# A change to a kernel

A Trainium2 kernel in Tile for eight cores. Each change is traced through the code before it is run; then its result is given, and at the end why.

## The inputs

From the reference program:

~~~python
kernel_name = 'mk_hybrid_d1_jaxref_r8_85cd35'
~~~

The reference program's inputs, by name, type and shape, before any split over the cores:

~~~text
L0_attn_a_x: bfloat16 [2, 2048, 128]
L0_attn_a_Wqkv: bfloat16 [384, 128]
L0_attn_a_Wproj: bfloat16 [128, 128]
L0_attn_a_bproj: bfloat16 [128]
L0_attn_b_W_pe: bfloat16 [8, 62]
L0_attn_b_b_pe: bfloat16 [62]
L0_attn_b_stt_energy: bfloat16 [1, 16, 1, 31]
L0_attn_b_W_fc: bfloat16 [128, 128]
L0_attn_b_gamma: bfloat16 [128]
L0_attn_b_beta: bfloat16 [128]
L0_ffn_ln_gamma: bfloat16 [128]
L0_ffn_ln_beta: bfloat16 [128]
L0_ffn_router_w: bfloat16 [8, 128]
L0_ffn_w12: bfloat16 [8, 1024, 128]
L0_ffn_w3: bfloat16 [8, 128, 512]
~~~

## The kernel

This version passes the check below. Parts that the changes do not touch are left out, as marked.

~~~python
from contextlib import ExitStack, contextmanager
import concourse.bass as bass
from concourse import mybir
from concourse.libnrt import PhysicalAddress, get_dma_mask_from_physical
from concourse.masks import make_identity
from concourse.replica_groups import logical_to_physical_core_id
BF = mybir.dt.bfloat16
F32 = mybir.dt.float32
I32 = mybir.dt.int32
U32 = mybir.dt.uint32
AF = mybir.ActivationFunctionType
ALU = mybir.AluOpType
AX = mybir.AxisListType
ET = mybir.EngineType
ALL = [list(range(8))]
NT = 4
CAP = 1280.0
def input_shard_spec():
    return {
        "L0_attn_a_x": ("core_a", ("core_b", "hbm"), None),
        "L0_ffn_w12": (None, ("core_a", "core_b", "hbm"), None),
        "L0_ffn_w3": (None, ("core_a", "core_b", "hbm"), None),
    }
def kernel(tc, ins, outs):
    nc = tc.nc
    ins = {k: v[:] for k, v in ins.items()}
    V, S, G, T = nc.vector, nc.scalar, nc.gpsimd, nc.tensor
    def flat(ap):
        return ap.rearrange("p a b -> p (a b)")
    @contextmanager
    def after(*engines):
        with ExitStack() as st:
            for e in engines:
                prev = next((i for i in reversed(nc.cur_bb.bb.instructions) if i.engine == e), None)
                if prev is not None:
                    st.enter_context(tc.issue_after(prev))
            yield
    @contextmanager
    def ordered(*engines):
        bb = nc.cur_bb
        last = bb.bb.instructions[-1]
        yield
        assert nc.cur_bb is bb
        traced = bb.bb.instructions
        start = next(k for k in reversed(range(len(traced))) if traced[k] is last) + 1
        prev = {}
        for i in traced[start:]:
            if i.engine in engines:
                if i.engine in prev:
                    tc.add_manual_dep(i, prev[i.engine].name, mybir.DependencyInfo(mybir.DependencyClass.NoSync, mybir.DependencyReason.DATA), reason="ordered")
                prev[i.engine] = i
    STRICT = (ET.PE, ET.DVE, ET.Activation)
    with (
        tc.sbuf_pool(name="const", bufs=1) as cp,
        tc.sbuf_pool(name="work", bufs=2) as wp,
        tc.sbuf_pool(name="one", bufs=1) as op,
        tc.tile_pool(name="dram", bufs=1, space=bass.MemoryType.DRAM) as dp,
        ExitStack() as psum,
    ):
        banks = [psum.enter_context(tc.psum_pool(name=f"bank{i}", bufs=1, reuse_waits="tile")) for i in range(8)]
        class Rot:
            def __init__(self, *idx):
                self.idx, self.k = idx, 0
            def tile(self, shape, dtype, name, tag=None):
                p = banks[self.idx[self.k % len(self.idx)]]
                self.k += 1
                return p.tile(shape, dtype, name=name, tag="bank")
        xb = cp.tile([128, NT, 128], BF, name="xb")
        nc.sync.dma_start(out=xb[:].rearrange("p (a b) c -> p a (b c)", b=2), in_=ins["L0_attn_a_x"].rearrange("o (a p b) c -> p (o a) (b c)", p=128, b=2))
        wq_raw = cp.tile([128, 3, 128], BF, name="wq_raw")
        nc.scalar.dma_start(out=wq_raw[:], in_=ins["L0_attn_a_Wqkv"].rearrange("(j e) c -> e j c", e=128))
        w12_raw = cp.tile([128, 8, 128], BF, name="w12_raw")
        nc.sync.dma_start(out=w12_raw[:], in_=ins["L0_ffn_w12"].rearrange("e f d -> f e d"))
        w3_raw = cp.tile([128, 512], BF, name="w3_raw")
        nc.scalar.dma_start(out=w3_raw[:], in_=ins["L0_ffn_w3"].rearrange("e d f -> (e d) f"))
        wp_raw = cp.tile([128, 128], BF, name="wp_raw")
        nc.sync.dma_start(out=wp_raw[:], in_=ins["L0_attn_a_Wproj"])
        bproj_row = cp.tile([1, 128], BF, name="bproj_row")
        nc.sync.dma_start(out=bproj_row[:], in_=ins["L0_attn_a_bproj"].unsqueeze(0))
        ident = cp.tile([128, 128], BF, name="ident")
        make_identity(nc, ident[:])
        eps = cp.tile([128, 3], F32, name="eps")
        for i, v in enumerate((1e-5, 1e-10, 1e-6)):
            V.memset(eps[:, i : i + 1], v)
        ones = cp.tile([128, 128], BF, name="ones")
        V.memset(ones[:], 1.0)
        maskh = cp.tile([128, 16], BF, name="maskh")
        G.memset(maskh[:], 1.0)
        G.affine_select(out=maskh[:], in_=maskh[:], pattern=[[-8, 16]], compare_op=ALU.is_ge, fill=0.0, base=0, channel_multiplier=1)
        G.affine_select(out=maskh[:], in_=maskh[:], pattern=[[8, 16]], compare_op=ALU.is_ge, fill=0.0, base=7, channel_multiplier=-1)
        mask8 = cp.tile([128, 16, 8], BF, name="mask8")
        G.tensor_copy(mask8[:], maskh[:].unsqueeze(2).broadcast_to([128, 16, 8]))
        pid = G.partition_id()
        i8 = cp.tile([128, 8], I32, name="i8")
        G.iota(i8[:], pattern=[[1, 8]], base=0, channel_multiplier=0)
        r8 = cp.tile([128, 8], F32, name="r8")
        G.tensor_copy(r8[:], i8[:])
        i84 = cp.tile([128, 2, 4], I32, name="i84")
        G.iota(i84[:], pattern=[[0, 2], [1, 4]], base=0, channel_multiplier=0)
        q8 = cp.tile([128, 8], F32, name="q8")
        G.tensor_copy(q8[:], flat(i84[:]))
        pidf = cp.tile([128, 1], F32, name="pidf")
        G.tensor_copy(pidf[:], r8[:, bass.ds(pid, 1)])
        qf = cp.tile([128, 1], F32, name="qf")
        G.tensor_copy(qf[:], q8[:, bass.ds(pid, 1)])
        b4f = cp.tile([128, 1], F32, name="b4f")
        G.tensor_tensor(b4f[:], pidf[:], qf[:], ALU.subtract)
        b4e = cp.tile([128, 1], F32, name="b4e")
        G.tensor_scalar(b4e[:], b4f[:], 4.0, None, ALU.add)
        ge4 = cp.tile([128, 8], F32, name="ge4")
        G.tensor_scalar(ge4[:], r8[:], b4f[:], None, ALU.is_ge)
        sel_bt = cp.tile([128, 8], F32, name="sel_bt")
        G.tensor_scalar(sel_bt[:], r8[:], b4e[:], None, ALU.is_lt)
        G.tensor_tensor(sel_bt[:], sel_bt[:], ge4[:], ALU.mult)
        def stat_tiles(nm):
            return (
                op.tile([128, NT, 6], F32, name=nm + "st"),
                op.tile([128, NT, 2], F32, name=nm + "mv"),
                op.tile([128, NT], F32, name=nm + "rs"),
            )
        def stat(s, xt, n):
            V.bn_stats(s[0][:, n, :], xt[:, n, :])
            V.bn_aggr(s[1][:, n, :], s[0][:, n, :])
        def rstd(s, mul, which, a=0, b=NT):
            S.activation(s[2][:, a:b], s[1][:, a:b, 1], AF.Abs_reciprocal_sqrt, bias=eps[:, which : which + 1], scale=mul)
        def preload(func, after):
            d = wp.tile([128, 1], F32, name="dummy")
            S.activation(d[:], after, func)
        def norm(out, xt, s, n, eng=None):
            (eng or V).tensor_scalar(out, xt, s[1][:, n, 0:1], s[2][:, n : n + 1], ALU.subtract, ALU.mult)
        def late_consts(c):
            tri2 = c["tri2"] = cp.tile([128, 2, 256], BF, name="tri2")
            for b in range(2):
                G.affine_select(out=tri2[:, b, :].rearrange("p (u v) -> p u v", u=2), in_=ones[:].unsqueeze(1).broadcast_to([128, 2, 128]), pattern=[[128, 2], [1, 128]], compare_op=ALU.is_ge, fill=0.0, base=-b, channel_multiplier=-2)
            pm1f = cp.tile([128, 1], F32, name="pm1f")
            G.tensor_scalar(pm1f[:], pidf[:], -1.0, None, ALU.add)
            selp = c["selp"] = cp.tile([128, 2, 8], F32, name="selp")
# ... lines 138 to 141 left out
            base_s = cp.tile([128, 1], F32, name="base_s")
            G.tensor_scalar(base_s[:], qf[:], 512.0, None, ALU.mult)
            iu = cp.tile([128, 5], I32, name="iu")
            G.iota(iu[:], pattern=[[128, 5]], base=-29, channel_multiplier=1)
            cntf = cp.tile([128, 5], F32, name="cntf")
            G.tensor_scalar(cntf[:], iu[:], base_s[:], None, ALU.add)
            posm = cp.tile([128, 1], F32, name="posm")
            G.tensor_scalar(posm[:], cntf[:, 0:1], 0.5, None, ALU.is_gt)
            G.tensor_scalar(cntf[:, 0:1], cntf[:, 0:1], 1.0, None, ALU.max)
            c["cntf"], c["posm"] = cntf, posm
            c["invc"] = cp.tile([128, 640], F32, name="invc")
            wblk = c["wblk"] = cp.tile([128, 62, 16], BF, name="wblk")
            G.tensor_tensor(wblk[:], wpe_rep[:].unsqueeze(2).broadcast_to([128, 62, 16]), maskh[:].unsqueeze(1).broadcast_to([128, 62, 16]), ALU.mult)
            bpeh = cp.tile([1, 62], BF, name="bpeh")
            G.tensor_copy(bpeh[:, 31:62], bpe_row[:, 31:62])
            G.tensor_scalar(bpeh[:, 0:31], bpe_row[:, 0:31], 0.5, None, ALU.mult)
            brow = c["brow"] = cp.tile([1, 62, 16], BF, name="brow")
            G.tensor_copy(brow[:], bpeh[:].unsqueeze(2).broadcast_to([1, 62, 16]))
            sttk = c["sttk"] = cp.tile([128, 31, 16], BF, name="sttk")
            G.tensor_copy(sttk[:], stt_hk[:].rearrange("p h k -> p k h"))
            CW = c["CW"] = cp.tile([128, 16, 8, 2, 9], BF, name="CW")
            cwo = c["cwo"] = cp.tile([128, 128], BF, name="cwo")
            G.memset(cwo[:], 1.0)
            skew = c["skew"] = dp.tile([NT, 128, 1024], BF, name="skew")
            c["oall"] = op.tile([128, 8, 2, 256], BF, name="oall")
            c["cid"] = cp.tile([128, 544, 2], BF, name="cid")
            G.memset(c["cid"][:, 542:544, :], 0.0)
        def late_pieces(c):
            rcn = cp.tile([128, 5], F32, name="rcn")
            dg = c["dg"] = cp.tile([128, 5, 128], F32, name="dg")
            zer = cp.tile([128, 1024], BF, name="zer")
            def counts():
                V.reciprocal(rcn[:], c["cntf"][:])
                V.tensor_tensor(rcn[:, 0:1], rcn[:, 0:1], c["posm"][:], ALU.mult)
            def diag(*js):
                def f():
                    for j in js:
                        G.tensor_scalar(dg[:, j, :], identf[:], rcn[:, j : j + 1], None, ALU.mult)
                return f
            def zero():
                G.memset(zer[:], 0.0)
                nc.sync.dma_start(out=c["skew"][:].rearrange("n p c -> p n c"), in_=zer[:].unsqueeze(1).broadcast_to([128, NT, 1024]))
            def one(i):
                return lambda: G.tensor_scalar(c["CW"][:, :, :, i, 8:9].rearrange("p a b c -> p (a b) c"), c["cwo"][:].unsqueeze(2), par[:, i : i + 1], None, ALU.mult)
            return {13: counts, 15: diag(0), 17: diag(1), 18: diag(2), 20: diag(3), 22: diag(4), 24: zero, 26: one(0), 28: one(1)}
        rep8 = cp.tile([8, 16, 8], BF, name="rep8")
        G.tensor_copy(rep8[:], ident[0:8, 0:8].unsqueeze(1).broadcast_to([8, 16, 8]))
        wf_raw = cp.tile([128, 128], BF, name="wf_raw")
        rt_raw = cp.tile([8, 128], BF, name="rt_raw")
        lngb_b = cp.tile([128, 2], BF, name="lngb_b")
        wpe8 = cp.tile([8, 62], BF, name="wpe8")
        bpe_row = cp.tile([1, 62], BF, name="bpe_row")
        stt_hk = cp.tile([128, 16, 31], BF, name="stt_hk")
        gb_bc = cp.tile([128, 2, 128], BF, name="gb_bc")
        with after(ET.SP):
            nc.sync.dma_start(out=rt_raw[:], in_=ins["L0_ffn_router_w"])
            nc.sync.dma_start(out=wpe8[:], in_=ins["L0_attn_b_W_pe"])
            nc.sync.dma_start(out=wf_raw[:], in_=ins["L0_attn_b_W_fc"])
            nc.sync.dma_start(out=lngb_b[:, 0:1], in_=ins["L0_ffn_ln_gamma"].unsqueeze(1))
            nc.sync.dma_start(out=lngb_b[:, 1:2], in_=ins["L0_ffn_ln_beta"].unsqueeze(1))
            nc.sync.dma_start(out=bpe_row[:], in_=ins["L0_attn_b_b_pe"].unsqueeze(0))
            nc.sync.dma_start(out=flat(stt_hk[:]), in_=ins["L0_attn_b_stt_energy"].rearrange("a h b k -> (a b) (h k)").broadcast_to([128, 496]))
            nc.sync.dma_start(out=gb_bc[:, 0, :], in_=ins["L0_attn_b_gamma"].unsqueeze(0).broadcast_to([128, 128]))
            nc.sync.dma_start(out=gb_bc[:, 1, :], in_=ins["L0_attn_b_beta"].unsqueeze(0).broadcast_to([128, 128]))
        W12 = cp.tile([128, 8, 8, 128], BF, name="W12")
        W3 = cp.tile([128, 8, 4, 128], BF, name="W3")
        kve = op.tile([128, 8, 9], F32, name="kve")
        x1 = op.tile([128, NT, 128], F32, name="x1")
        s1 = stat_tiles("m1")
        C = {}
        identf = cp.tile([128, 128], F32, name="identf")
        lngb = cp.tile([128, 2], F32, name="lngb")
        ebase = cp.tile([128, 4], F32, name="ebase")
        onesf = cp.tile([128, 128], F32, name="onesf")
        tri_s = cp.tile([128, 128], BF, name="tri_s")
        tri = cp.tile([128, 128], BF, name="tri")
        sel_lt = cp.tile([128, 8], F32, name="sel_lt")
        wpe_rep = cp.tile([128, 62], BF, name="wpe_rep")
        wfcT = cp.tile([128, 128], BF, name="wfcT")
        rtT = cp.tile([128, 8], BF, name="rtT")
        par = cp.tile([128, 2], F32, name="par")
        alt = cp.tile([1, 2, 128], BF, name="alt")
        def pool_consts():
            make_identity(nc, identf[:])
            G.tensor_copy(lngb[:], lngb_b[:])
            G.memset(onesf[:], 1.0)
            G.memset(ebase[:], 2.718281828459045)
            G.affine_select(out=tri[:], in_=ones[:], pattern=[[1, 128]], compare_op=ALU.is_ge, fill=0.0, base=0, channel_multiplier=-1)
            G.affine_select(out=tri_s[:], in_=ones[:], pattern=[[1, 128]], compare_op=ALU.is_ge, fill=0.0, base=-1, channel_multiplier=-1)
            G.tensor_scalar(sel_lt[:], r8[:], pidf[:], None, ALU.is_lt)
        pp0, pp1, pj0, pj1, pt_ = Rot(0, 1), Rot(3, 4), Rot(2), Rot(5), Rot(6, 7)
        if True:
            wqT = cp.tile([128, 3, 128], BF, name="wqT")
            xn = op.tile([128, NT, 128], BF, name="xn")
            xnT = op.tile([128, 512], BF, name="xnT")
            phik = op.tile([128, NT, 128], BF, name="phik")
            vx = op.tile([128, NT, 129], BF, name="vx")
            phiq = op.tile([128, 512], BF, name="phiq")
            w12m = cp.tile([128, 8, 128], BF, name="w12m")
            w3m = cp.tile([128, 4, 128], BF, name="w3m")
            wprojT = cp.tile([128, 128], BF, name="wprojT")
            kvm = op.tile([128, 16, 8], F32, name="kvm")
            kvs = op.tile([128, 9], F32, name="kvs")
            sa = stat_tiles("a")
            def phi_act(ps):
                e = wp.tile([128, 512], BF, name="phie", bufs=3)[:, 0 : ps.shape[1]]
                S.activation(e, ps, AF.Exp)
                return e
            def phi_dve(out, ps, e):
                V.tensor_scalar(e, e, 1.0, None, ALU.min)
                V.scalar_tensor_tensor(out, ps, 0.0, e, ALU.max, ALU.add)
            with ordered(*STRICT):
                preload(AF.Abs_reciprocal_sqrt, eps[:, 0:1])
                pt = pt_.tile([128, 1024], BF, name="pt", tag="t")
                for j in range(3):
                    T.transpose(pt[:, 128 * j : 128 * j + 128], wq_raw[:, j, :], ident[:])
                S.copy(flat(wqT[:]), pt[:, 0:384])
                V.memset(vx[:, :, 128:129], 1.0)
# ... lines 260 to 265 left out
                ptx = [pt_.tile([128, 1024], BF, name=f"ptx{i}", tag="t") for i in range(2)]
                for n in range(NT):
                    norm(xn[:, n, :], xb[:, n, :], sa, n)
                    T.transpose(ptx[n // 2][:, 128 * (n % 2) : 128 * (n % 2) + 128], xn[:, n, :], ident[:])
                V.tensor_copy(xnT[:, 0:256], ptx[0][:, 0:256])
                S.copy(xnT[:, 256:512], ptx[1][:, 0:256])
                kps = [p_.tile([128, 2, 128], F32, name=f"kps{i}", tag="p") for i, p_ in enumerate((pp0, pp1))]
                for n in range(NT):
                    T.matmul(kps[n // 2][:, n % 2, :], xnT[:, 128 * n : 128 * n + 128], wqT[:, 1, :], start=True, stop=True)
                vps = pp0.tile([128, 512], F32, name="vps", tag="p")
# ... lines 276 to 281 left out
                pt12 = pt_.tile([128, 1024], BF, name="pt12", tag="t")
                for e in range(8):
                    T.transpose(pt12[:, 128 * e : 128 * e + 128], w12_raw[:, e, :], ident[:])
                S.copy(flat(w12m[:]), pt12[:])
                qps = pp1.tile([128, 512], F32, name="qps", tag="p")
                T.matmul(qps[:], wqT[:, 0, :], xnT[:], start=True, stop=True)
                kvps = pp0.tile([128, 129], F32, name="kvps", tag="p")
# ... lines 289 to 295 left out
                pt3 = pt_.tile([128, 1024], BF, name="pt3", tag="t")
                for c in range(4):
                    T.transpose(pt3[:, 128 * c : 128 * c + 128], w3_raw[:, 128 * c : 128 * c + 128], ident[:])
                T.transpose(pt3[:, 512:640], wp_raw[:], ident[:])
                S.copy(flat(w3m[:]), pt3[:, 0:512])
                S.copy(wprojT[:], pt3[:, 512:640])
                preload(AF.Abs_reciprocal_sqrt, eps[:, 0:1])
                prj = [p_.tile([128, 2, 128], F32, name=f"prj{i}", tag="prj") for i, p_ in enumerate((pj0, pj1))]
                for n in range(NT):
                    T.matmul(prj[n // 2][:, n % 2, :], ident[:], xb[:, n, :], start=(n % 2 == 0), stop=False, skip_group_check=True)
                for n in range(NT):
                    T.matmul(prj[n // 2][:, n % 2, :], ones[0:1, :], bproj_row[:], start=False, stop=False, skip_group_check=True)
                ptw = pt_.tile([128, 1024], BF, name="ptw", tag="t")
                T.transpose(ptw[:, 0:128], wf_raw[:], ident[:])
                T.transpose(ptw[:, 128:136], rt_raw[:], ident[0:8, 0:8])
                V.memset(alt[:], 0.0)
                V.memset(alt[:, 0, 0:128:2], 1.0)
                V.memset(alt[:, 1, 1:128:2], 1.0)
                wrp = pp1.tile([128, 64], F32, name="wrp", tag="p")
# ... lines 315 to 324 left out
                def send12(i):
                    cc.remote_dma_broadcast_einops(W12[:, :, 2 * i : 2 * i + 2, :], w12m[:, 2 * i : 2 * i + 2, :], remote_sem=s[i], repeat="R p e f -> S p R e f")
                send12(0)
                cc.remote_dma_broadcast_einops(kve[:], kvs[:], remote_sem=s[5], repeat="R p f -> S p R f")
                cc.remote_dma_broadcast_einops(W3[:], w3m[:], remote_sem=s[4], repeat="R p e f -> S p R e f")
                for i in range(1, 4):
                    send12(i)
                cc.wait_inc(s[5], 16, acquire=[kve[:]])
                with after(ET.Pool):
                    pool_consts()
                    late_consts(C)
                for i in range(4):
                    cc.wait_inc(s[i], 16, acquire=[W12[:, :, 2 * i : 2 * i + 2, :]])
                cc.wait_inc(s[4], 16, acquire=[W3[:]])
            def warm(n):
                jk = pt_.tile([128, 1024], BF, name="jk", tag="t")
                for _ in range(n):
                    T.transpose(jk[:, 0:128], ident[:], ident[:])
            with ordered(*STRICT):
                kvt = op.tile([128, 8, 9], F32, name="kvt")
                V.tensor_tensor(kvt[:], kve[:], sel_bt[:].unsqueeze(2).broadcast_to([128, 8, 9]), ALU.mult)
                kvsum = op.tile([128, 9], F32, name="kvsum")
                V.tensor_reduce(kvsum[:], kvt[:].rearrange("p r f -> p f r"), AX.X, ALU.add)
                KS = op.tile([128, 128], BF, name="KS")
                V.tensor_scalar(KS[:], flat(mask8[:]), kvsum[:, 8:9], None, ALU.mult)
                warm(14)
                KV = op.tile([128, 16, 8], BF, name="KV")
                V.tensor_tensor(KV[:], kvsum[:, 0:8].unsqueeze(1).broadcast_to([128, 16, 8]), mask8[:], ALU.mult)
                attT = op.tile([128, 512], BF, name="attT")
                dn, oo = [], []
                for i in range(2):
                    d_ = (pp0, pp1)[i].tile([128, 256], F32, name=f"dn{i}", tag="p")
                    T.matmul(d_[:], KS[:], phiq[:, 256 * i : 256 * i + 256], start=True, stop=True)
                    dn.append(d_)
                for i in range(2):
                    o_ = (pp0, pp1)[i].tile([128, 256], F32, name=f"oo{i}", tag="p")
                    T.matmul(o_[:], flat(KV[:]), phiq[:, 256 * i : 256 * i + 256], start=True, stop=True)
                    oo.append(o_)
                warm(6)
                for i in range(2):
                    cs_ = slice(256 * i, 256 * i + 256)
                    dq = wp.tile([128, 256], F32, name="dq")
                    S.activation(dq[:], dn[i][:], AF.Square, bias=eps[:, 2:3])
                    S.activation(dq[:], dq[:], AF.Abs_reciprocal_sqrt)
                    V.tensor_tensor(attT[:, cs_], oo[i][:], dq[:], ALU.mult)
                    for n in (2 * i, 2 * i + 1):
                        T.matmul(prj[i][:, n % 2, :], attT[:, 128 * n : 128 * n + 128], wprojT[:], start=False, stop=True, skip_group_check=True)
                warm(14)
                for n in range(NT):
                    V.bn_stats(s1[0][:, n, :], prj[n // 2][:, n % 2, :])
                for n in range(NT):
                    V.bn_aggr(s1[1][:, n, :], s1[0][:, n, :])
                rstd(s1, 1.0 + 1e-5, 1)
                preload(AF.Silu, s1[2][:, 0:1])
                xh1 = op.tile([128, NT, 128], F32, name="xh")
                def x1_copy(i):
                    S.copy(x1[:, 2 * i : 2 * i + 2, :], prj[i][:])
                for n in range(NT):
                    norm(xh1[:, n, :], prj[n // 2][:, n % 2, :], s1, n)
        def moe(xh, nm, xin, done, hook=None, first=None, act_half=1, split=False, ahead=2):
            pg, pu, pm = Rot(0, 1, 2), Rot(3, 4, 5), Rot(6, 7)
            items = [(e, c, None) for e in range(7) for c in range(4)]
            items += [(7, c, a) for a in range(2) for c in range(4)] if split else [(7, c, None) for c in range(4)]
            N = len(items)
# ... lines 389 to 393 left out
            with ordered(*STRICT):
                ptf = [pm.tile([128, 256], F32, name=f"ptf{i}", tag="m") for i in range(2)]
                xT = op.tile([128, 512], BF, name="xT")
                xTb = op.tile([128, 512], F32, name="xTb")
                xlo = op.tile([128, 512], BF, name="xlo")
                early = {}
                if act_half:
                    for n in tiles(None):
                        T.transpose(ptf[n // 2][:, 128 * (n % 2) : 128 * (n % 2) + 128], xh[:, n, :], identf[:])
                for i in range(2):
                    half = slice(256 * i, 256 * i + 256)
                    for n in () if act_half else tiles(i):
                        T.transpose(ptf[i][:, 128 * (n % 2) : 128 * (n % 2) + 128], xh[:, n, :], identf[:])
                    if i == act_half:
                        S.activation(xT[:, half], ptf[i][:], AF.Identity, bias=lngb[:, 1:2], scale=lngb[:, 0:1])
                    else:
                        V.tensor_scalar(xT[:, half], ptf[i][:], lngb[:, 0:1], lngb[:, 1:2], ALU.mult, ALU.add)
                    if i == 0:
                        for k in range(ahead):
                            early[k] = (pg.tile([128, 512], F32, name="g", tag="g"), pu.tile([128, 512], F32, name="u", tag="u"))
                            for j in range(2):
                                T.matmul(early[k][j][:, half], W12[:, 4 * j + k, 0, :], xT[:, half], start=True, stop=True)
                if first is not None:
                    for i in range(2):
                        first(i)
# ... lines 419 to 421 left out
                gate = op.tile([128, NT, 8], F32, name="gate")
                acc = op.tile([128, NT, 128], F32, name=nm + "acc")
                def ffn1(k):
# ... lines 425 to 430 left out
                    g = (g0 or pg.tile([128, 512], F32, name="g", tag="g"))[:, 0:w]
                    T.matmul(g[:, v], W12[:, c, e, :], xT[:, t], start=True, stop=True)
                    sg = wp.tile([128, 512], BF, name="sg", bufs=4)[:, 0:w]
                    S.activation(sg, g, AF.Silu)
                    u = (u0 or pu.tile([128, 512], F32, name="u", tag="u"))[:, 0:w]
                    T.matmul(u[:, v], W12[:, 4 + c, e, :], xT[:, t], start=True, stop=True)
                    if k == 31 and not split:
                        ub = wp.tile([128, 256], BF, name="ub")
                        S.copy(ub[:], u[:, 256:512])
                        u = u, ub
                    if k in (1, 3, 5, 7):
                        ub = wp.tile([128, 512], BF, name="ub")
# ... lines 443 to 445 left out
                def hmul(k):
                    sg, u = hs[k]
                    h = wp.tile([128, 512], BF, name="h", bufs=9)[:, 0 : sg.shape[1]]
                    if k == 31 and not split:
                        V.tensor_tensor(h[:, 0:256], sg[:, 0:256], u[0][:, 0:256], ALU.mult)
                        h1 = wp.tile([128, 256], BF, name="h1", bufs=1)
                        G.tensor_tensor(h1[:], sg[:, 256:512], u[1][:], ALU.mult)
                        hs[k] = h, h1
                        return
                    V.tensor_tensor(h, sg, u, ALU.mult)
                    hs[k] = h
                def ffn2(k):
                    e, c, a = items[k]
                    if a == 1 and c == 0:
                        ys[e] = pu.tile([128, NT, 128], F32, name="yl", tag="u")
                    elif e not in ys:
                        ys[e] = pm.tile([128, NT, 128], F32, name="y", tag="m")
                    y = ys[e]
                    if k == 31 and not split:
                        return
                    h = hs.pop(k)
                    for i, n in enumerate(tiles(a)):
# ... lines 468 to 471 left out
                def evacuate(e, i):
                    y = ys[e]
                    if i == 0 or e not in yws:
                        yws[e] = wp.tile([128, NT, 128], F32, name="yw", bufs=3)
                    for n in (2 * i, 2 * i + 1):
                        S.activation(yws[e][:, n, :], y[:, n, :], AF.Copy, scale=gate[:, n, e : e + 1])
                    if e >= 5:
                        half = slice(2 * i, 2 * i + 2)
                        G.tensor_tensor(acc[:, half, :], yws[e][:, half, :], acc[:, half, :], ALU.add)
                    elif i == 1:
                        G.tensor_tensor(acc[:], yws[e][:], (xin if e == 0 else acc)[:], ALU.add)
                lg = pm.tile([128, NT, 8], F32, name="lg", tag="m")
                cps = pm.tile([128, NT + 1, 8], F32, name="cps", tag="m")
                lgs = op.tile([128, NT, 8], F32, name="lgs")
                srt = op.tile([128, NT, 8], F32, name="srt")
                sri = op.tile([128, NT, 8], U32, name="sri")
                idx = op.tile([128, NT, 2], F32, name="idx")
                oh = op.tile([128, 2, NT, 8], F32, name="oh")
                mask = op.tile([128, NT, 8], BF, name="mask")
                posl = op.tile([128, NT + 1, 8], F32, name="posl")
                cev = op.tile([128, 8, 8], F32, name=nm + "cev")
                d2 = op.tile([128, NT], F32, name="d2")
                sm = op.tile([128, NT], F32, name="sm")
                p12 = op.tile([128, 2, NT], F32, name="p12")
                gw = op.tile([128, 2, NT, 8], F32, name="gw")
                cm = op.tile([128, 8, 8], F32, name="cm")
                pre = op.tile([128, 8], F32, name="pre")
                kept = op.tile([128, NT, 8], F32, name="kept")
                def r_low():
                    for i in range(2):
                        V.scalar_tensor_tensor(xlo[:, 256 * i : 256 * i + 256], ptf[i][:], lngb[:, 0:1], xTb[:, 256 * i : 256 * i + 256], ALU.mult, ALU.subtract)
                def r_logits():
                    for n in range(NT):
                        T.matmul(lg[:, n, :], xT[:, 128 * n : 128 * n + 128], rtT[:], start=True, stop=False)
                        T.matmul(lg[:, n, :], xlo[:, 128 * n : 128 * n + 128], rtT[:], start=False, stop=True)
                def r_max():
                    V.tensor_scalar(lgs[:], lg[:], -1e4, 1e4, ALU.max, ALU.min)
                    for n in range(NT):
                        V.max(srt[:, n, :], lgs[:, n, :])
                def r_index():
                    for n in range(NT):
                        V.max_index(sri[:, n, :], srt[:, n, :], lgs[:, n, :])
                    G.tensor_copy(idx[:], sri[:, :, 0:2])
                def r_onehot():
                    V.tensor_tensor(
                        oh[:].rearrange("p k n e -> p n k e"),
                        r8[:].unsqueeze(1).unsqueeze(1).broadcast_to([128, NT, 2, 8]),
                        idx[:].unsqueeze(3).broadcast_to([128, NT, 2, 8]),
                        ALU.is_equal,
                    )
                    G.tensor_tensor(mask[:], oh[:, 0], oh[:, 1], ALU.add)
# ... lines 523 to 535 left out
                def r_exchange():
                    V.tensor_copy(posl[:], cps[:])
                    with tc.collective(replica_groups=ALL, shared_outs=[cev[:]], sems=1) as cc:
                        (rsem,) = cc.sems
                        cc.remote_dma_broadcast_einops(cev[:], posl[:, NT, :], remote_sem=rsem, repeat="R p f -> S p R f")
                        cc.wait_inc(rsem, 16, acquire=[cev[:]])
                def r_gate():
                    V.reciprocal(p12[:, 0], sm[:])
                    G.tensor_tensor(p12[:, 1], d2[:], p12[:, 0], ALU.mult)
                    G.tensor_tensor(gw[:], oh[:], p12[:].unsqueeze(3).broadcast_to([128, 2, NT, 8]), ALU.mult)
                    G.tensor_tensor(gate[:], gw[:, 0], gw[:, 1], ALU.add)
                def r_prefix():
                    G.tensor_tensor(cm[:], cev[:], sel_lt[:].unsqueeze(2).broadcast_to([128, 8, 8]), ALU.mult)
                    V.tensor_reduce(pre[:], cm[:].rearrange("p r e -> p e r"), AX.X, ALU.add)
                    V.tensor_scalar(pre[:], pre[:], -1.0, CAP - 0.5, ALU.mult, ALU.add)
                def r_kept():
                    V.tensor_tensor(kept[:], posl[:, 0:NT, :], pre[:].unsqueeze(1).broadcast_to([128, NT, 8]), ALU.is_lt)
                    G.tensor_tensor(gate[:], gate[:], kept[:], ALU.mult)
                steps = {1: [r_low], 2: [r_logits], 3: [r_max], 4: [r_index], 5: [r_onehot], 6: [r_count], 7: [r_exchange], 8: [r_gate], 9: [r_prefix], 10: [r_kept]}
                todo, k2, freed = [], 0, {-2: 0, -1: 0}
                for j in range(N + 4):
# ... lines 557 to 563 left out
                    if j >= 11:
                        for e, a in [f for f in finished]:
# ... lines 566 to 573 left out
                            elif e == 7:
                                assert not todo or split
                                done(a, ys[7], acc, gate)
                            else:
# ... lines 578 to 598 left out
                def last(a):
                    for b in range(2):
                        T.matmul(ys[7][:, 2 * a + b, :], hs[31][a][:, 128 * b : 128 * b + 128], W3[:, :, 3, 112:128], start=False, stop=True, skip_group_check=True)
                if not split:
                    done(ys[7], acc, gate, last)
                else:
# ... lines 605 to 607 left out
        x2 = op.tile([128, NT, 128], F32, name="x2")
# ... lines 609 to 613 left out
            def add(n):
                V.scalar_tensor_tensor(x2[:, n, :], y[:, n, :], gate[:, n, 7:8], acc[:, n, :], ALU.mult, ALU.add)
            def bn(n):
                V.bn_stats(sb[0][:, n, :], x2[:, n, :])
            def ag(n):
                V.bn_aggr(sb[1][:, n, :], sb[0][:, n, :])
# ... lines 620 to 624 left out
        x3 = op.tile([128, NT, 128], F32, name="x3")
        s2 = stat_tiles("m2")
        tri2, selp, invc, wblk, brow, sttk, _, CW, skew, cid = (C[k] for k in ("tri2", "selp", "invc", "wblk", "brow", "sttk", "par", "CW", "skew", "cid"))
        xh2 = op.tile([128, NT, 128], F32, name="xh2")
        dg = C["dg"]
        pg, pu, pt_, pm = Rot(0, 1), Rot(2, 3), Rot(4, 5), Rot(6, 7)
        with ordered(*STRICT):
            ipss = []
            for h_ in range(2):
                ips = pt_.tile([128, 512], F32, name="ips", tag="m")
                w_ = 512 if h_ == 0 else 128
                T.matmul(ips[:, 0:w_], onesf[:], dg[:].rearrange("p a b -> p (a b)")[:, 512 * h_ : 512 * h_ + w_], start=True, stop=True)
                ipss.append(ips)
            for h_ in range(2):
                w_ = 512 if h_ == 0 else 128
                S.copy(invc[:, 512 * h_ : 512 * h_ + w_], ipss[h_][:, 0:w_])
            preload(AF.Tanh, sb[2][:, 2:3])
            def warm(n):
                jk = pg.tile([128, 1024], BF, name="jk")
                for _ in range(n):
                    T.transpose(jk[:, 0:128], ident[:], ident[:])
            warm(8)
            ybh = op.tile([128, NT, 128], BF, name="ybh")
            ybl = op.tile([128, NT, 128], BF, name="ybl")
            yb = op.tile([128, NT, 128], F32, name="yb")
            x2b = op.tile([128, NT, 128], F32, name="x2b")
            cs = pm.tile([128, 512], F32, name="cs", tag="m")
            for n in range(NT):
                norm(ybh[:, n, :], x2[:, n, :], sb, n)
                a, b = divmod(n, 2)
                if n == 2:
                    for m in range(2):
                        T.matmul(cs[:, 256:512], ybh[:, m, :], ones[:].unsqueeze(1).broadcast_to([128, 2, 128]), start=(m == 0), stop=False)
                T.matmul(cs[:, 256 * a : 256 * a + 256], ybh[:, n, :], tri2[:, b, :], start=(n == 0), stop=(b == 1))
            warm(8)
            tail = op.tile([128, 30], F32, name="tail")
            V.tensor_copy(tail[:], cs[:, 482:512])
            te = op.tile([128, 8, 30], F32, name="te")
            with tc.collective(replica_groups=ALL, shared_outs=[te[:]], sems=1) as cc:
                (rsem,) = cc.sems
                cc.remote_dma_broadcast_einops(te[:], tail[:], remote_sem=rsem, repeat="R p f -> S p R f")
                with after(ET.Pool):
                    norm(yb[:, 0, :], x2[:, 0, :], sb, 0, G)
                cc.wait_inc(rsem, 16, acquire=[te[:]])
            gps, dpss, ths, ens = [], [], {}, {}
            def bias_mm(n):
                gp = pg.tile([128, 496], F32, name="gp", tag="g")
                dps = pu.tile([128, 496], F32, name="dps", tag="u")
                T.matmul(gp[:], ones[0:1, :], brow[:, 31:62, :].rearrange("p k h -> p (k h)"), start=True, stop=False)
                T.matmul(dps[:], ones[0:1, :], brow[:, 0:31, :].rearrange("p k h -> p (k h)"), start=True, stop=False)
                gps.append(gp)
                dpss.append(dps)
            bias_mm(0)
            bias_mm(1)
            jp = op.tile([128, 2, 8], F32, name="jp")
            pre2 = op.tile([128, 2], F32, name="pre2")
            ciT = op.tile([128, 512], BF, name="ciT")
            cih = op.tile([128, 30], BF, name="cih")
            V.tensor_tensor(jp[:], te[:, :, 29].unsqueeze(1).broadcast_to([128, 2, 8]), selp[:], ALU.mult)
            V.tensor_reduce(pre2[:], jp[:], AX.X, ALU.add)
            for n in range(NT):
# ... lines 686 to 690 left out
            def windows_pe(hb):
                pw = pt_.tile([128, 8, 128], BF, name="pw", tag="t")
                for b in range(8):
                    w0 = 64 * (8 * hb + b)
                    T.transpose(pw[:, b, :], cidf[:, w0 : w0 + 128], ident[:])
                return pw
            def windows_act(hb, pw):
                pwv = pw[:].rearrange("p b (i q d) -> p b i q d", i=2, q=8)
                for i in range(2):
                    S.activation(CW[:, 8 * hb : 8 * hb + 8, :, i, 0:8], pwv[:, :, i], AF.Copy, scale=par[:, i : i + 1])
            cv = op.tile([128, NT, 128], BF, name="cv")
            cvT = op.tile([128, 512], BF, name="cvT")
            vg = op.tile([128, NT, 128], F32, name="vg")
            sc = stat_tiles("c")
            Bts = []
            def energy_mm(n):
                gp, dps = gps[n], dpss[n]
                lhs = ciT[:, 128 * n : 128 * n + 128]
                T.matmul(gp[:], lhs, wblk[:, 31:62, :].rearrange("p k h -> p (k h)"), start=False, stop=True)
                T.matmul(dps[:], lhs, wblk[:, 0:31, :].rearrange("p k h -> p (k h)"), start=False, stop=True)
            def e_tanh(n):
                ths[n] = wp.tile([128, 496], BF, name="th")
                S.activation(ths[n][:], gps[n][:], AF.Tanh, scale=0.5)
            def e_mul(n):
                ens[n] = wp.tile([128, 31, 16], BF, name="en", bufs=3)
                V.scalar_tensor_tensor(ens[n][:].rearrange("p k h -> p (k h)"), ths[n][:], 1.0, dpss[n][:], ALU.add, ALU.mult)
            def e_add(n, eng):
                eng.tensor_tensor(ens[n][:], ens[n][:], sttk[:], ALU.add)
            mxs = {}
            def e_max(n):
                mxs[n] = wp.tile([128, 16], BF, name="mx")
                V.tensor_reduce(mxs[n][:], ens[n][:].rearrange("p k h -> p h k"), AX.X, ALU.max)
            def e_sub(n):
                V.tensor_tensor(ens[n][:], ens[n][:], mxs[n][:].unsqueeze(1).broadcast_to([128, 31, 16]), ALU.subtract)
            def e_exp(n):
                we = wp.tile([128, 31, 16], BF, name="we")
                S.activation(we[:].rearrange("p k h -> p (k h)"), ens[n][:].rearrange("p k h -> p (k h)"), AF.Exp)
                sk = skew[n]
                dst = bass.AP(sk.tensor, sk.offset, [[32 * 1024, 4], [1040, 32], [1, 496]])
                nc.sync.dma_start(out=dst, in_=we[:].rearrange("p k h -> p (k h)"))
            def e_read(n):
                Bt = wp.tile([128, 1024], BF, name="Bt", bufs=4)
                with after(ET.SP):
                    nc.sync.dma_start(out=Bt[:], in_=skew[n])
                Bts.append(Bt)
            energy_mm(0)
            energy_mm(1)
            G.tensor_copy(cid[:, 30:542, :], ciT[:].unsqueeze(2).broadcast_to([128, 512, 2]))
            G.tensor_copy(cid[:, 0:30, :], cih[:].unsqueeze(2).broadcast_to([128, 30, 2]))
            e_tanh(0)
            e_tanh(1)
# ... lines 742 to 777 left out
            G.tensor_tensor(ybl[:], yb[:], ybh[:], ALU.subtract)
            G.tensor_tensor(x2b[:], x2[:], gb_bc[:, 1:2, :].broadcast_to([128, NT, 128]), ALU.add)
            fcs = []
            for a in (0, 2):
                fc = (pg if a == 0 else pu).tile([128, 2, 128], F32, name="fc", tag="g")
                for n in (a, a + 1):
                    T.matmul(fc[:, n - a, :], ident[:], ybh[:, n, :], start=(n == a), stop=False, skip_group_check=True)
                    T.matmul(fc[:, n - a, :], ident[:], ybl[:, n, :], start=False, stop=False, skip_group_check=True)
                    fcs.append(fc[:, n - a, :])
            pt_ = Rot(4, 1, 3, 5)
            ats, pos, ptcs = {}, {}, {}
            pair = lambda a: slice(a, a + 2)
            def c_trans(n):
                Bv = Bts[n][:].rearrange("p (j q) -> p q j", q=8)
                ats[n] = []
                for i in range(2):
                    pa = pt_.tile([128, 4, 128], BF, name="pa", tag="t")
                    for q in range(4):
                        T.transpose(pa[:, q, :], Bv[:, 4 * i + q, :], ident[:])
                    at = wp.tile([128, 4, 128], BF, name=f"at{i}", bufs=3)
                    if i == 0:
                        S.copy(at[:], pa[:])
                    else:
                        V.tensor_copy(at[:], pa[:])
                    ats[n].append(at)
            def c_conv(n):
                at = ats[n]
                pos[n] = po = pm.tile([128, 8, 2, 9], F32, name="po", tag="m")
                for q in range(8):
                    for b in range(4):
                        T.matmul(po[32 * b : 32 * b + 32, q].rearrange("p i m -> p (i m)"), at[q // 4][:, q % 4, 32 * b : 32 * b + 32], CW[:, 4 * n + b, q].rearrange("p i m -> p (i m)"), start=True, stop=True, tile_position=(0, 32 * b))
            def c_norm(n):
                po = pos[n]
                rc = wp.tile([128, 8, 2], F32, name="rc")
                V.reciprocal(rc[:], po[:, :, :, 8])
                V.tensor_tensor(cv[:, n, :].rearrange("p (i q d) -> p q i d", i=2, q=8), po[:, :, :, 0:8], rc[:].unsqueeze(3).broadcast_to([128, 8, 2, 8]), ALU.mult)
            def c_ft(n):
                ptcs[n] = pt_.tile([128, 1024], BF, name="ptc", tag="t")
                T.transpose(ptcs[n][:, 0:128], cv[:, n, :], ident[:])
                S.copy(cvT[:, 128 * n : 128 * n + 128], ptcs[n][:, 0:128])
            def c_fm(n):
                a, b = divmod(n, 2)
                T.matmul(fcs[n], cvT[:, 256 * a + b : 256 * a + 256 : 2], wfcT[:], start=False, stop=True, skip_group_check=True)
            def c_stat(a):
                for n in (a, a + 1):
                    V.bn_stats(sc[0][:, n, :], fcs[n])
                for n in (a, a + 1):
                    V.bn_aggr(sc[1][:, n, :], sc[0][:, n, :])
            def c_rs(a):
                rstd(sc, 1.0, 2, a, a + 2)
            def c_vg(a):
                for n in (a, a + 1):
                    V.scalar_tensor_tensor(vg[:, n, :], fcs[n], sc[1][:, n, 0:1], gb_bc[:, 0, :], ALU.subtract, ALU.mult)
            def c_x3(a):
                for n in (a, a + 1):
                    V.scalar_tensor_tensor(x3[:, n, :], vg[:, n, :], sc[2][:, n : n + 1], x2b[:, n, :], ALU.mult, ALU.add)
            def c_x3s(a):
                for n in (a, a + 1):
                    V.bn_stats(s2[0][:, n, :], x3[:, n, :])
                for n in (a, a + 1):
                    V.bn_aggr(s2[1][:, n, :], s2[0][:, n, :])
                rstd(s2, 1.0 + 1e-5, 1, a, a + 2)
            def c_xh(a):
                for n in (a, a + 1):
                    norm(xh2[:, n, :], x3[:, n, :], s2, n)
            c_trans(0)
            preload(AF.Abs_reciprocal_sqrt, eps[:, 0:1])
            c_conv(0)
            c_norm(0)
            c_trans(1)
            c_ft(0)
            c_conv(1)
            c_norm(1)
            c_ft(1)
            c_fm(0)
            c_fm(1)
            c_stat(0)
# ... lines 855 to 857 left out
            c_trans(3)
            c_conv(2)
            c_norm(2)
            c_conv(3)
            c_ft(2)
            c_x3(0)
            c_norm(3)
            c_ft(3)
            c_x3s(0)
            c_fm(2)
            c_fm(3)
            c_stat(2)
            c_rs(2)
            c_xh(0)
            c_vg(2)
            c_x3(2)
            c_x3s(2)
            preload(AF.Silu, s2[2][:, 2:3])
            c_xh(2)
        ob = op.tile([128, NT, 128], BF, name="ob")
        def done2(a, y, acc, gate):
            for n in (2 * a, 2 * a + 1):
                V.scalar_tensor_tensor(ob[:, n, :], y[:, n, :], gate[:, n, 7:8], acc[:, n, :], ALU.mult, ALU.add)
        moe(xh2, "m2", x3, done2, act_half=0, split=True, ahead=3)
        oall = C["oall"]
        of = outs[0][:].rearrange("b (r a p e) c -> p (b r) a (e c)", r=4, a=2, e=2)
        with tc.collective(replica_groups=ALL, shared_outs=[oall[:]], sems=4) as cc:
            for arm in tc.SwitchCoreId([ET.Pool, ET.SP]):
# ... lines 886 to 888 left out
                def addr(r):
                    return PhysicalAddress.from_phys(logical_to_physical_core_id(base + r, node), node_id=node)
                def mask(r):
                    return get_dma_mask_from_physical(addr(r).phys, addr(0).phys)
                root = addr(0)
                for a in range(2 if rank else 0):
# ... lines 895 to 905 left out
~~~

## The check

Each version is built for the chip and then run in the instruction-level simulator with its race detector on. The run must end, and the outputs must be finite and agree with the reference within bounds. A version can fail by a data race, a semaphore race, a deadlock, NaN or inf, wrong values, a read of memory that it has not written, or a refusal by the build. The simulator fills memory that was never written with NaN and refuses most reads of bytes that still belong to an earlier tile. Tile gives a tile its slot at its first write; tiles of one tag take their slots in the order in which the code first writes them, while other ready work may be reordered; a deadlock over slots is found when the kernel is built.

## Change 1, to the kernel above

~~~diff
--- before.py
+++ after.py
@@ -49,6 +49,10 @@
                 if i.engine in prev:
                     tc.add_manual_dep(i, prev[i.engine].name, mybir.DependencyInfo(mybir.DependencyClass.NoSync, mybir.DependencyReason.DATA), reason="ordered")
                 prev[i.engine] = i
+    def warm(n, bank):
+        jk = banks[bank].tile([128, 1024], BF, name="jk", tag="bank")
+        for _ in range(n):
+            T.transpose(jk[:, 0:128], ident[:], ident[:])
     STRICT = (ET.PE, ET.DVE, ET.Activation)
     with (
         tc.sbuf_pool(name="const", bufs=1) as cp,
@@ -155,10 +159,9 @@
             bpeh = cp.tile([1, 62], BF, name="bpeh")
             G.tensor_copy(bpeh[:, 31:62], bpe_row[:, 31:62])
             G.tensor_scalar(bpeh[:, 0:31], bpe_row[:, 0:31], 0.5, None, ALU.mult)
-            brow = c["brow"] = cp.tile([1, 62, 16], BF, name="brow")
-            G.tensor_copy(brow[:], bpeh[:].unsqueeze(2).broadcast_to([1, 62, 16]))
-            sttk = c["sttk"] = cp.tile([128, 31, 16], BF, name="sttk")
-            G.tensor_copy(sttk[:], stt_hk[:].rearrange("p h k -> p k h"))
+            c["brow"] = cp.tile([1, 62, 16], BF, name="brow")
+            c["bpeh"] = bpeh
+            c["sttk"] = cp.tile([128, 31, 16], BF, name="sttk")
             CW = c["CW"] = cp.tile([128, 16, 8, 2, 9], BF, name="CW")
             cwo = c["cwo"] = cp.tile([128, 128], BF, name="cwo")
             G.memset(cwo[:], 1.0)
@@ -183,7 +186,11 @@
                 nc.sync.dma_start(out=c["skew"][:].rearrange("n p c -> p n c"), in_=zer[:].unsqueeze(1).broadcast_to([128, NT, 1024]))
             def one(i):
                 return lambda: G.tensor_scalar(c["CW"][:, :, :, i, 8:9].rearrange("p a b c -> p (a b) c"), c["cwo"][:].unsqueeze(2), par[:, i : i + 1], None, ALU.mult)
-            return {13: counts, 15: diag(0), 17: diag(1), 18: diag(2), 20: diag(3), 22: diag(4), 24: zero, 26: one(0), 28: one(1)}
+            def brow():
+                G.tensor_copy(c["brow"][:], c["bpeh"][:].unsqueeze(2).broadcast_to([1, 62, 16]))
+            def sttk():
+                G.tensor_copy(c["sttk"][:], stt_hk[:].rearrange("p h k -> p k h"))
+            return {11: brow, 12: sttk, 13: counts, 15: diag(0), 17: diag(1), 18: diag(2), 20: diag(3), 22: diag(4), 24: zero, 26: one(0), 28: one(1)}
         rep8 = cp.tile([8, 16, 8], BF, name="rep8")
         G.tensor_copy(rep8[:], ident[0:8, 0:8].unsqueeze(1).broadcast_to([8, 16, 8]))
         wf_raw = cp.tile([128, 128], BF, name="wf_raw")
@@ -336,10 +343,6 @@
                 for i in range(4):
                     cc.wait_inc(s[i], 16, acquire=[W12[:, :, 2 * i : 2 * i + 2, :]])
                 cc.wait_inc(s[4], 16, acquire=[W3[:]])
-            def warm(n):
-                jk = pt_.tile([128, 1024], BF, name="jk", tag="t")
-                for _ in range(n):
-                    T.transpose(jk[:, 0:128], ident[:], ident[:])
             with ordered(*STRICT):
                 kvt = op.tile([128, 8, 9], F32, name="kvt")
                 V.tensor_tensor(kvt[:], kve[:], sel_bt[:].unsqueeze(2).broadcast_to([128, 8, 9]), ALU.mult)
@@ -347,7 +350,7 @@
                 V.tensor_reduce(kvsum[:], kvt[:].rearrange("p r f -> p f r"), AX.X, ALU.add)
                 KS = op.tile([128, 128], BF, name="KS")
                 V.tensor_scalar(KS[:], flat(mask8[:]), kvsum[:, 8:9], None, ALU.mult)
-                warm(14)
+                warm(14, 6)
                 KV = op.tile([128, 16, 8], BF, name="KV")
                 V.tensor_tensor(KV[:], kvsum[:, 0:8].unsqueeze(1).broadcast_to([128, 16, 8]), mask8[:], ALU.mult)
                 attT = op.tile([128, 512], BF, name="attT")
@@ -360,7 +363,7 @@
                     o_ = (pp0, pp1)[i].tile([128, 256], F32, name=f"oo{i}", tag="p")
                     T.matmul(o_[:], flat(KV[:]), phiq[:, 256 * i : 256 * i + 256], start=True, stop=True)
                     oo.append(o_)
-                warm(6)
+                warm(18, 6)
                 for i in range(2):
                     cs_ = slice(256 * i, 256 * i + 256)
                     dq = wp.tile([128, 256], F32, name="dq")
@@ -369,7 +372,9 @@
                     V.tensor_tensor(attT[:, cs_], oo[i][:], dq[:], ALU.mult)
                     for n in (2 * i, 2 * i + 1):
                         T.matmul(prj[i][:, n % 2, :], attT[:, 128 * n : 128 * n + 128], wprojT[:], start=False, stop=True, skip_group_check=True)
-                warm(14)
+                    if i == 0:
+                        warm(9, 6)
+                warm(26, 6)
                 for n in range(NT):
                     V.bn_stats(s1[0][:, n, :], prj[n // 2][:, n % 2, :])
                 for n in range(NT):
@@ -639,11 +644,7 @@
                 w_ = 512 if h_ == 0 else 128
                 S.copy(invc[:, 512 * h_ : 512 * h_ + w_], ipss[h_][:, 0:w_])
             preload(AF.Tanh, sb[2][:, 2:3])
-            def warm(n):
-                jk = pg.tile([128, 1024], BF, name="jk")
-                for _ in range(n):
-                    T.transpose(jk[:, 0:128], ident[:], ident[:])
-            warm(8)
+            warm(8, 0)
             ybh = op.tile([128, NT, 128], BF, name="ybh")
             ybl = op.tile([128, NT, 128], BF, name="ybl")
             yb = op.tile([128, NT, 128], F32, name="yb")
@@ -656,7 +657,7 @@
                     for m in range(2):
                         T.matmul(cs[:, 256:512], ybh[:, m, :], ones[:].unsqueeze(1).broadcast_to([128, 2, 128]), start=(m == 0), stop=False)
                 T.matmul(cs[:, 256 * a : 256 * a + 256], ybh[:, n, :], tri2[:, b, :], start=(n == 0), stop=(b == 1))
-            warm(8)
+            warm(8, 1)
             tail = op.tile([128, 30], F32, name="tail")
             V.tensor_copy(tail[:], cs[:, 482:512])
             te = op.tile([128, 8, 30], F32, name="te")
@@ -840,6 +841,7 @@
             def c_xh(a):
                 for n in (a, a + 1):
                     norm(xh2[:, n, :], x3[:, n, :], s2, n)
+            warm(18, 1)
             c_trans(0)
             preload(AF.Abs_reciprocal_sqrt, eps[:, 0:1])
             c_conv(0)
@@ -866,6 +868,7 @@
             c_x3s(0)
             c_fm(2)
             c_fm(3)
+            warm(11, 5)
             c_stat(2)
             c_rs(2)
             c_xh(0)
~~~

### Trace

1. Hunks in the diff's order.
 - A kernel-level `warm(n, bank)` is added. It takes a [128, 1024] BF tile from `banks[bank]`, tag "bank", and issues `n` transposes of `ident` into its first 128 columns.
 - `late_consts` no longer fills `brow` and `sttk`. It only makes their tiles and stores `c["bpeh"]`.
 - `late_pieces` gains functions `brow` and `sttk` under keys 11 and 12.
 - The first local `warm`, which used `pt_` = Rot(6, 7), is removed. Its three calls become `warm(14, 6)`, `warm(18, 6)` and `warm(26, 6)`, and a new `warm(9, 6)` runs at `i == 0`.
 - The second local `warm`, which used `pg` = Rot(0, 1), is removed. Its calls become `warm(8, 0)` and `warm(8, 1)`.
 - `warm(18, 1)` is added before `c_trans(0)`.
 - `warm(11, 5)` is added between `c_fm(3)` and `c_stat(2)`.

2. Names in the new `warm`. It stands before `banks` and `ident` are assigned, but both are locals of `kernel` and are looked up at call time. The first call comes long after `banks = [...]` and `make_identity(nc, ident[:])`. The tile is 1024 × 2 = 2048 bytes, one bank. The transpose takes bf16 and writes bf16 to 128 contiguous columns, an even run starting on a 4-byte boundary. The Trainium skill says that a PE transpose writes the input dtype to PSUM. The operands are legal.

3. Attention phase, bank 6. Could `jk` take bank 6 while an earlier tile there still has a reader later in the code? That would close a cycle on the strict PE order if that reader needs PE work behind `jk`.
 - The earlier users of banks 6 and 7 are `pt`, `ptx`, `pt12`, `pt3` and `ptw`, whose last readers are partly in lines left out.
 - Before the change, the first two warms took one bank each through Rot(6, 7), so both were claimed by the time `warm(6)` was reached.
 - Between the first warm and the second, the printed lines are `KV`, `attT`, the `dn` and `oo` matmuls. None reads a tile of bank 6 or 7, so any reader is traced ahead of the first warm.
 - `warm(14, 6)` therefore waits only on earlier work. The later three wait on the previous `jk`, whose only accessors are earlier PE instructions. No cycle arises.

4. Do these transposes hurt the open `prj` groups? The skill says that a 2-byte transpose clears the written bits of its bank as `first_mm` does. `prj[0]` is in bank 2 and `prj[1]` in bank 5; `dn` and `oo` are in banks 0, 1 and 3, 4 by Rot. Bank 6 holds none of them. At `i == 0`, `warm(9, 6)` follows the two matmuls into bank 2 and precedes those into bank 5, so neither partial sum is touched. Afterwards `moe` takes `ptf0` in bank 6 and `ptf1` in bank 7, once `jk` is released.

5. Does removing the `pg` tiles shift the rotation? Previously two warms took k = 0 and 1, so `bias_mm(0)` got k = 2, bank 0, and `bias_mm(1)` bank 1. Now they get k = 0 and 1: banks 0 and 1 again. Two is the length of the Rot, so every later `pg` tile keeps its bank. The explicit 0 and 1 match the old places, and the `cs` matmuls in bank 6 or 7 are outside both.

6. `warm(18, 1)`. Four `gp` tiles are needed, as `gps[n]` runs over NT = 4; they take banks 0, 1, 0, 1, and the fifth `pg` tile, `fc` for a = 0, takes bank 0. The `pu` sequence gives `fc` for a = 2 bank 2. So bank 1 last held `gps[3]`, whose reader is `e_tanh(3)`, in the lines left out. Is it traced earlier? Right after the new line, `c_trans(0)` takes `pt_` = Rot(4, 1, 3, 5) and its second `pa` lands in bank 1. That `pa` needed the same release in the passing code, with only PE transposes and `S.copy` of the first `pa` between. That copy has nothing to do with `gps[3]`, so the release depends on nothing new. The open `fc` groups in banks 0 and 2 keep their bits.

7. `warm(11, 5)`. Following `pt_`: `c_trans(0)` takes 4, 1; `c_trans(1)` 3, 5; `c_ft(0)` 4; `c_ft(1)` 1; lines 855 to 857 are left out and must hold `c_trans(2)`, since `c_conv(2)` uses `ats[2]`, giving 3, 5; `c_trans(3)` 4, 1; `c_ft(2)` 3; `c_ft(3)` 5. So bank 5 holds `ptcs[3]`, read by the `S.copy` into `cvT`. `c_fm(3)` reads that `cvT` slice and is ahead on PE. The reader is already done when the warm starts. `c_stat(2)` reads `fcs` in bank 2, a different bank from the warming transposes. The next `moe` takes bank 5 through `pu` = Rot(3, 4, 5), after `jk`.

8. The moved constants. Who writes `c["brow"]` and `c["sttk"]` before they are read?
 - `C` is filled by `late_consts(C)` before the first `moe`; `late_pieces` reads `c["brow"]`, `c["bpeh"]` and `c["sttk"]` under those keys. `bpeh` is written by two Pool ops on all 62 columns and then stored.
 - `stt_hk` is a local of `kernel`, loaded by DMA much earlier. The inner function names `brow` and `sttk` are local to `late_pieces` and shadow nothing needed there.
 - Readers: `bias_mm` reads `brow` and `e_add` reads `sttk`, both in the third phase, after the first `moe`. That loop runs j = 0..N+3, at least 0..35, so 11 and 12 fall inside it like 13 to 28.
 - The line that calls the hook is left out. On the printed evidence the table already supplies `dg`, the zeroed `skew` and the ninth column of `CW`, all needed later.

9. Neighbours on Pool. The two `tensor_copy` calls are SBUF to SBUF, legal there. They wait on `bpeh` and `stt_hk`, both already underway, so Pool cannot block on later work. Being traced before the readers, their writes are ordered ahead of the PE and `e_add` reads by Tile's dependency tracking. Leaving the `after(ET.Pool)` block drops only a scheduling edge.

10. Weighing. No new open accumulation group shares a bank with a warm, and no claim on a bank precedes a pending reader in code order. Buffer sizes are unchanged. The riskiest new access is `jk` in bank 5 at `warm(11, 5)`, closed by `c_fm(3)` needing `cvT` from `ptcs[3]`. The remaining uncertainty is the unseen hook call for keys 11 and 12. The forecast is a pass.

Verdict before the run: it passes the check (chance of passing: 88 in 100).

### Result

The version passed the check.

## Why change 1 passed

A near version deadlocked:

~~~text
concourse.bass_interp.DeadlockException: Deadlock detected!
Tile jk_1594 (needed by I-1595, InstMatmult from kernel.py::55) is waiting for a slot of tag 'bank' of pool 'bank5' (bufs=1); all of that tag's slots are held by u_1589.
If the tiles on a line above must be live at the same time, raise bufs= for their tag or give some of them another tag.
Core 0, ins I-1596, InstMatmult from kernel.py::55 deadlocked waiting for instruction I-1595, InstMatmult from kernel.py::55 to start in instruction I-1596
Core 0, ins I-1597, InstMatmult from kernel.py::55 deadlocked waiting for instruction I-1596, InstMatmult from kernel.py::55 to start in instruction I-1597
[cut]
~~~

From that version to this one:

~~~diff
--- before.py
+++ after.py
@@ -410,6 +410,4 @@
                     for n in () if act_half else tiles(i):
                         T.transpose(ptf[i][:, 128 * (n % 2) : 128 * (n % 2) + 128], xh[:, n, :], identf[:])
-                    if not act_half:
-                        warm(7, 5)
                     if i == act_half:
                         S.activation(xT[:, half], ptf[i][:], AF.Identity, bias=lngb[:, 1:2], scale=lngb[:, 0:1])
~~~

The change fixes each `warm` tile to one bank, each bank pool having `bufs=1`. A tile gets the bank only once the earlier tile's accessors are done, and `ordered(*STRICT)` keeps PE in code order. So a `warm` may stand only where no instruction behind it on PE must run before that bank is freed.

The near version broke this rule. With `act_half=0` it ran `warm(7, 5)` on both trips of `for i in range(2)`. On trip 0, after the warm, `for k in range(ahead)` with `ahead=3` takes `u` from `pu` = `Rot(3, 4, 5)`: banks 3, 4, 5. Only the first half of each is written; the rest follows in `ffn1`. On trip 1 the next `jk` needs bank 5. The message says so: `jk_1594` waits for `bank5`, held by `u_1589`. What would finish that `u` stands behind the warm on PE.

The printed version has no warm there. Its bank 5 warm stands after `c_fm(3)`, which reads `cvT` copied from `ptcs[3]`, the likely last holder. On the printed lines, the bank 6 warms wait on no later reader, and the bank 0 and 1 warms meet releases the old order also needed.

On a chip. No chip run of this version is shown, and a pass in the simulator leaves that open.

The trace in hindsight. The forecast was right. Step 7 decided it: it followed `pt_` to bank 5, found `ptcs[3]` there, and placed its `S.copy` ahead of `c_fm(3)` on the path PE must take. Recounted, the twelve tiles go 4, 1, 3, 5 three times, so `c_ft(3)` does take 5. The rotation in step 5 and the banks in step 6 also recount correctly.



Step 7 rested on left-out lines for `c_trans(2)`, step 6 for the place of `e_tanh(3)`, step 3 for readers of the early tiles, and step 8 for the hook call. The pass in the simulator settles that these met no deadlock and that `brow` and `sttk` were filled before their reads.

To carry over. When a dummy tile is pinned to a one-slot PSUM bank under a strict PE order, find the tile that holds the bank at that point on every loop trip, and check that all its remaining writers and readers can run without any PE instruction behind the dummy.
